# A change to a kernel

A Trainium2 kernel in Tile for eight cores. Each change is traced through the code before it is run; then its result is given, and at the end why.

## The inputs

From the reference program:

~~~python
kernel_name = 'mk_flamingo_gated_d1_seqx_r8_f49a71'
~~~

The reference program's inputs, by name, type and shape, before any split over the cores:

~~~text
x: bfloat16 [32, 64, 128]
ctx_1024: bfloat16 [32, 64, 128]
g_xattn: bfloat16 [1]
g_ffn: bfloat16 [1]
L0_xattn_wq: bfloat16 [128, 128]
L0_xattn_bq: bfloat16 [128]
L0_xattn_wk: bfloat16 [128, 128]
L0_xattn_bk: bfloat16 [128]
L0_xattn_wv: bfloat16 [128, 128]
L0_xattn_bv: bfloat16 [128]
L0_xattn_wo: bfloat16 [128, 128]
L0_xattn_bo: bfloat16 [128]
L0_ffn_Wr: bfloat16 [128, 8]
L0_ffn_br: bfloat16 [8]
L0_ffn_Wg: bfloat16 [8, 128, 512]
L0_ffn_Wu: bfloat16 [8, 128, 512]
L0_ffn_Wd: bfloat16 [8, 512, 128]
~~~

## The kernel

This version passes the check below.

~~~python
from concourse import mybir
BF = mybir.dt.bfloat16
F32 = mybir.dt.float32
ALU = mybir.AluOpType
ACT = mybir.ActivationFunctionType
AX = mybir.AxisListType
ET = mybir.EngineType
E_ = 8
D = 128
H = 512
SCALE = 8 ** -0.5
NEG = -3.0e38
def input_shard_spec():
    mesh = ("core_a", "core_b", "hbm")
    return {"x": (mesh, None, None), "ctx_1024": (mesh, None, None)}
def kernel(tc, ins, outs):
    nc = tc.nc
    out = outs[0]
    V, S, G, T, SP = nc.vector, nc.scalar, nc.gpsimd, nc.tensor, nc.sync
    with tc.sbuf_pool(name="c", bufs=1) as cp, tc.sbuf_pool(name="h", bufs=3) as hp_, tc.psum_pool(
        name="big", bufs=4
    ) as pb, tc.psum_pool(name="pm", bufs=4) as pm, tc.manual_schedule(
        engines={ET.PE, ET.Activation, ET.DVE, ET.Pool}
    ):
        x_sb = cp.tile([128, 2, D], BF, name="x_sb")
        c_sb = cp.tile([128, 2, D], BF, name="c_sb")
        wq = cp.tile([128, D], BF, name="wq")
        wk = cp.tile([128, D], BF, name="wk")
        wv = cp.tile([128, D], BF, name="wv")
        wo = cp.tile([128, D], BF, name="wo")
        bqk = cp.tile([128, 2], BF, name="bqk")
        rows = cp.tile([1, 2, D], BF, name="rows")
        bc = cp.tile([128, 10], BF, name="bc")
        wr_sb = cp.tile([128, E_], BF, name="wr_sb")
        wg = cp.tile([128, E_, H], BF, name="wg")
        wu = cp.tile([128, E_, H], BF, name="wu")
        wd = cp.tile([128, E_, 4, D], BF, name="wd")
        S.preload_act_table_set("natural_log_exp_and_others")
        SP.dma_start(out=x_sb[:], in_=ins["x"].rearrange("(t s) q d -> (s q) t d", t=2))
        SP.dma_start(out=c_sb[:], in_=ins["ctx_1024"].rearrange("(t s) q d -> (s q) t d", t=2))
        SP.dma_start(out=wk[:], in_=ins["L0_xattn_wk"][:, :])
        SP.dma_start(out=wq[:], in_=ins["L0_xattn_wq"][:, :])
        SP.dma_start(out=bqk[:, 1:2], in_=ins["L0_xattn_bk"][:].unsqueeze(1))
        SP.dma_start(out=wv[:], in_=ins["L0_xattn_wv"][:, :])
        SP.dma_start(out=wo[:], in_=ins["L0_xattn_wo"][:, :])
        SP.dma_start(out=wr_sb[:], in_=ins["L0_ffn_Wr"][:, :])
        SP.dma_start(out=rows[0:1, 1, :], in_=ins["L0_xattn_bo"][:].unsqueeze(0))
        SP.dma_start(out=bc[:, 8:9], in_=ins["g_xattn"][:].unsqueeze(0).to_broadcast([128, 1]))
        SP.dma_start(out=bc[:, 9:10], in_=ins["g_ffn"][:].unsqueeze(0).to_broadcast([128, 1]))
        SP.dma_start(out=bc[:, 0:8], in_=ins["L0_ffn_br"][:].unsqueeze(0).to_broadcast([128, 8]))
        def load_w(which, e):
            s = slice(e, e + 2)
            if which == "d":
                SP.dma_start(out=wd[:, s, :, :], in_=ins["L0_ffn_Wd"][s].rearrange("e (p c) d -> p e c d", c=4))
            else:
                dst, src = (wg, "L0_ffn_Wg") if which == "g" else (wu, "L0_ffn_Wu")
                SP.dma_start(out=dst[:, s, :], in_=ins[src][s].rearrange("e d h -> d e h"))
        for w, e in (("g", 0), ("g", 2), ("u", 0), ("g", 4), ("g", 6), ("u", 2), ("d", 0), ("u", 4), ("d", 2), ("u", 6), ("d", 4), ("d", 6)):
            load_w(w, e)
        ident = cp.tile([128, 128], BF, name="ident")
        identf = cp.tile([128, 128], F32, name="identf")
        maskn = cp.tile([128, 64], BF, name="maskn")
        maskt = cp.tile([128, 64], BF, name="maskt")
        id64x = cp.tile([128, 64, 8], BF, name="id64x")
        kmask = cp.tile([128, 8], F32, name="kmask")
        kmx = cp.tile([128, 8, 64], BF, name="kmx")
        blk = cp.tile([128, 128], BF, name="blk")
        ones = cp.tile([1, 128], BF, name="ones")
        om = cp.tile([128, 128], BF, name="om")
        mhalf = cp.tile([128, 1], F32, name="mhalf")
        mone = cp.tile([128, 2], F32, name="mone")
        eps = cp.tile([128, 1], F32, name="eps")
        vx = cp.tile([128, 2, 16, 2, 9], BF, name="vx")
        V.memset(ident[:], 1.0)
        V.memset(maskn[:], 0.0)
        V.memset(maskt[:], 0.0)
        V.memset(mhalf[:], -0.5)
        V.memset(mone[:], -1.0)
        V.memset(eps[:], 1e-5)
        V.memset(blk[:], 0.0)
        V.memset(blk[0:64, 0:64], 1.0)
        V.memset(blk[64:128, 64:128], 1.0)
        V.memset(ones[:], 1.0)
        V.memset(om[:], 1.0 / 128)
        G.affine_select(out=ident[:], in_=ident[:], pattern=[[-1, 128]], compare_op=ALU.is_equal, fill=0.0, base=0, channel_multiplier=1)
        for m, sg_ in ((maskn, 1), (maskt, -1)):
            for h in range(2):
                sl = slice(64 * h, 64 * h + 64)
                G.affine_select(out=m[sl, :], in_=m[sl, :], pattern=[[-sg_, 64]], compare_op=ALU.is_ge, fill=NEG, base=0, channel_multiplier=sg_)
        G.dma_start(out=bqk[:, 0:1], in_=ins["L0_xattn_bq"][:].unsqueeze(1))
        G.dma_start(out=rows[0:1, 0, :], in_=ins["L0_xattn_bv"][:].unsqueeze(0))
        G.memset(vx[:], 0.0)
        for s2 in range(2):
            G.memset(vx[64 * s2 : 64 * s2 + 64, :, :, s2, 8], 1.0)
        V.tensor_tensor(
            out=id64x[:], in0=ident[:, 0:64].unsqueeze(2).to_broadcast([128, 64, 8]),
            in1=ident[:, 64:128].unsqueeze(2).to_broadcast([128, 64, 8]), op=ALU.add,
        )
        V.tensor_reduce(out=kmask[:], in_=ident[:].rearrange("p (r h j) -> p h r j", r=2, j=8), axis=AX.XY, op=ALU.max)
        V.tensor_copy(out=kmx[:], in_=kmask[:].unsqueeze(2).to_broadcast([128, 8, 64]))
        tps = {}
        smat = {}
        stm = {}
        def score_bank(t, b):
            z = pb.tile([128, 8, 64], F32, name=f"s{t}{b}", tag="big")
            T.matmul(out=z[:], lhsT=ident[:], rhs=maskn[:].unsqueeze(1).to_broadcast([128, 8, 64]), start=True, stop=False, skip_group_check=True)
            smat[t, b] = z
        def score_t_bank(t, b):
            z = pb.tile([128, 64, 8], F32, name=f"st{t}{b}", tag="big")
            T.matmul(out=z[:], lhsT=ident[:], rhs=maskt[:].unsqueeze(2).to_broadcast([128, 64, 8]), start=True, stop=False, skip_group_check=True)
            stm[t, b] = z
        xn = cp.tile([128, 2, D], BF, name="xn")
        st = cp.tile([128, 2, 6], F32, name="st")
        mv = cp.tile([128, 2, 2], F32, name="mv")
        rs = cp.tile([128, 2, 1], F32, name="rs")
        wT = cp.tile([128, 3, 128], BF, name="wT")
        woP = cp.tile([128, 2, 128], BF, name="woP")
        cT = cp.tile([128, 2, 128], BF, name="cT")
        xnT = cp.tile([128, 2, 128], BF, name="xnT")
        kb = cp.tile([128, 4, 64], BF, name="kb")
        kbig = cp.tile([128, 4, 8, 64], BF, name="kbig")
        qT = cp.tile([128, 2, 128], BF, name="qT")
        bqkf = cp.tile([128, 2], F32, name="bqkf")
        def ln_sum(t, src, st_, mv_):
            V.bn_stats(out=st_[:, t, :], in_=src)
            V.bn_aggr(out=mv_[:, t, :], in_=st_[:, t, :])
        def rstd_act(t, mv_, rs_):
            S.activation(out=rs_[:, t, :], in_=mv_[:, t, 1:2], func=ACT.Ln, bias=eps[:])
            S.activation(out=rs_[:, t, :], in_=rs_[:, t, :], func=ACT.Exp, scale=-0.5)
        def rstd_pool(t, mv_, rs_):
            V.tensor_scalar(out=rs_[:, t, :], in0=mv_[:, t, 1:2], scalar1=1e-5, scalar2=None, op0=ALU.add)
            G.tensor_tensor(out=rs_[:, t, :], in0=rs_[:, t, :], in1=mhalf[:], op=ALU.pow)
        def w_t(i, w):
            pw = pm.tile([128, 128], BF, name="pw", tag="m")
            T.transpose(out=pw[:], in_=w[:], identity=ident[:])
            if i == 1:
                V.tensor_copy(out=wT[:, i, :], in_=pw[:])
            else:
                S.copy(out=wT[:, i, :], in_=pw[:])
        def wo_t_pe():
            tps["wo"] = pw = pm.tile([128, 2, 128], BF, name="pw", tag="m")
            for h2 in range(2):
                for s2 in range(2):
                    T.transpose(out=pw[64 * s2 : 64 * s2 + 64, h2, :], in_=wo[:, 64 * h2 : 64 * h2 + 64], identity=ident[:])
        def wo_t_cp():
            S.copy(out=woP[:], in_=tps["wo"][:])
        def norm1(t):
            V.tensor_scalar(out=xn[:, t, :], in0=x_sb[:, t, :], scalar1=mv[:, t, 0:1], scalar2=rs[:, t, :], op0=ALU.subtract, op1=ALU.mult)
        def xn_trans(t):
            pxn = pm.tile([128, 128], BF, name="pxn", tag="m")
            T.transpose(out=pxn[:], in_=xn[:, t, :], identity=ident[:])
            if t == 0:
                V.tensor_copy(out=xnT[:, t, :], in_=pxn[:])
            else:
                S.copy(out=xnT[:, t, :], in_=pxn[:])
        def warm(n, big=False):
            pz = (pb if big else pm).tile([128, 512], F32, name="pz", tag="big" if big else "m")
            T.matmul(out=pz[:, 0:n], lhsT=ident[:], rhs=kmx[:].rearrange("p a b -> p (a b)")[:, 0:n], start=True, stop=True)
        def q_proj(t):
            pq = pm.tile([128, 128], F32, name="pq", tag="m")
            T.matmul(out=pq[:], lhsT=wT[:, 1, :], rhs=xnT[:, t, :], start=True, stop=True)
            S.activation(out=qT[:, t, :], in_=pq[:], func=ACT.Identity, bias=bqkf[:, 0:1], scale=SCALE)
        def k_bias(t):
            S.activation(out=kb[:, 2 * t : 2 * t + 2], in_=pk[:, 2 * t : 2 * t + 2], func=ACT.Identity, bias=bqkf[:, 1:2])
        def k_mask(eng, ss):
            n = ss.stop - ss.start
            eng.tensor_tensor(out=kbig[:, ss], in0=kb[:, ss].unsqueeze(2).to_broadcast([128, n, 8, 64]), in1=kmx[:].unsqueeze(1).to_broadcast([128, n, 8, 64]), op=ALU.mult)
        def scores(t, b):
            r = slice(64 * b, 64 * b + 64)
            for s2 in range(2):
                T.matmul(
                    out=smat[t, b][64 * s2 : 64 * s2 + 64], lhsT=qT[r, t, 64 * s2 : 64 * s2 + 64],
                    rhs=kbig[r, 2 * t + s2, :, :], start=False, stop=True, skip_group_check=True,
                )
        def scores_t(t, b, h0=0, h1=8):
            r = slice(64 * b, 64 * b + 64)
            for hs in range(h0, h1):
                for s2 in range(2):
                    T.matmul(
                        out=stm[t, b][64 * s2 : 64 * s2 + 64, :, hs], lhsT=kbig[r, 2 * t + s2, hs, :],
                        rhs=qT[r, t, 64 * s2 : 64 * s2 + 64], start=False, stop=False, skip_group_check=True,
                    )
        score_bank(0, 0)
        score_bank(0, 1)
        score_t_bank(0, 0)
        score_t_bank(0, 1)
        ln_sum(0, x_sb[:, 0, :], st, mv)
        rstd_act(0, mv, rs)
        ln_sum(1, x_sb[:, 1, :], st, mv)
        pc = pm.tile([128, 2, 128], BF, name="pc", tag="m")
        for t in range(2):
            T.transpose(out=pc[:, t, :], in_=c_sb[:, t, :], identity=ident[:])
        V.tensor_copy(out=cT[:], in_=pc[:])
        w_t(0, wk)
        norm1(0)
        warm(384)
        pwq = pm.tile([128, 128], BF, name="pwq", tag="m")
        T.transpose(out=pwq[:], in_=wq[:], identity=ident[:])
        pk = pm.tile([128, 4, 64], F32, name="pk", tag="m")
        T.matmul(out=pk[:], lhsT=wT[:, 0, :], rhs=cT[:].rearrange("p a (b c) -> p (a b) c", c=64), start=True, stop=True)
        V.tensor_copy(out=bqkf[:, 1:2], in_=bqk[:, 1:2])
        V.tensor_copy(out=wT[:, 1, :], in_=pwq[:])
        V.tensor_copy(out=identf[:], in_=ident[:])
        xn_trans(0)
        k_bias(0)
        k_bias(1)
        warm(256)
        G.tensor_scalar(out=bqkf[:, 0:1], in0=bqk[:, 0:1], scalar1=SCALE, scalar2=None, op0=ALU.mult)
        rstd_pool(1, mv, rs)
        k_mask(V, slice(0, 2))
        q_proj(0)
        k_mask(G, slice(3, 4))
        norm1(1)
        scores(0, 0)
        scores(0, 1)
        k_mask(V, slice(2, 3))
        xn_trans(1)
        nmx = cp.tile([128, 2, 2, 8], BF, name="nmx")
        pT = {}
        dgs = {}
        def row_max(t, b):
            V.tensor_reduce(out=nmx[:, t, b, :], in_=smat[t, b][:], axis=AX.X, op=ALU.max, negate=True)
        def max_diag(t, b):
            dgs[t, b] = dg = hp_.tile([128, 64, 8], BF, name="dg")
            V.tensor_tensor(out=dg[:], in0=id64x[:], in1=nmx[:, t, b, :].unsqueeze(1).to_broadcast([128, 64, 8]), op=ALU.mult)
        def sub_exp(t, b):
            T.matmul(out=stm[t, b][:], lhsT=blk[:], rhs=dgs[t, b][:], start=False, stop=True, skip_group_check=True)
            p = cp.tile([128, 8, 64], BF, name=f"p{t}{b}")
            S.activation(out=p[:], in_=stm[t, b][:].rearrange("p a c -> p c a"), func=ACT.Exp)
            pT[t, b] = p
        pos = {}
        def attend(t, b):
            if b == 0:
                pos[t] = pm.tile([128, 8, 2, 9], F32, name="po", tag="m")
            for hs in range(8):
                T.matmul(out=pos[t][64 * b : 64 * b + 64, hs], lhsT=pT[t, b][:, hs, :], rhs=vx[:, t, 8 * b + hs], start=True, stop=True)
        x1 = cp.tile([128, 2, D], F32, name="x1")
        wrc = cp.tile([128, E_], F32, name="wrc")
        ri = cp.tile([128, 2, 8, 2, 1], F32, name="ri")
        on = cp.tile([128, 2, 128], BF, name="on")
        oT = cp.tile([128, 2, 128], BF, name="oT")
        st2 = cp.tile([128, 2, 6], F32, name="st2")
        mv2 = cp.tile([128, 2, 2], F32, name="mv2")
        rs2 = cp.tile([128, 2, 1], F32, name="rs2")
        xn2 = cp.tile([128, 2, D], BF, name="xn2")
        xn2T = cp.tile([128, 2, 128], BF, name="xn2T")
        x1T = cp.tile([128, 2, 128], F32, name="x1T")
        xsT = cp.tile([128, 2, E_, 128], BF, name="xsT")
        lg = cp.tile([128, 2, E_], F32, name="lg")
        m8 = cp.tile([128, 2, 8], F32, name="m8")
        ex = cp.tile([128, 2, E_], F32, name="ex")
        sm = cp.tile([128, 2, 1], F32, name="sm")
        gt = cp.tile([128, 2, E_], BF, name="gt")
        def o_recip(t):
            V.reciprocal(out=ri[:, t], in_=pos[t][:, :, :, 8:9])
        def o_norm(t):
            V.tensor_tensor(
                out=on[:, t].rearrange("p (s h c) -> p h s c", s=2, c=8), in0=pos[t][:, :, :, 0:8],
                in1=ri[:, t].to_broadcast([128, 8, 2, 8]), op=ALU.mult,
            )
        def o_trans_pe(t):
            tps["o", t] = pot = pm.tile([128, 128], BF, name="pot", tag="m")
            T.transpose(out=pot[:], in_=on[:, t, :], identity=ident[:])
        def o_trans_cp(t):
            V.tensor_copy(out=oT[:, t, :], in_=tps["o", t][:])
        def o_trans(t):
            o_trans_pe(t)
            o_trans_cp(t)
        pas = {}
        def o_bias(t):
            pas[t] = pm.tile([128, 128], F32, name="pa", tag="m")
            T.matmul(out=pas[t][:], lhsT=ones[0:1, :], rhs=rows[0:1, 1, :], start=True, stop=False, skip_group_check=True)
        def o_proj(t):
            for h2 in range(2):
                for s2 in range(2):
                    r = slice(64 * s2, 64 * s2 + 64)
                    T.matmul(out=pas[t][r, :], lhsT=oT[r, t, 64 * h2 : 64 * h2 + 64], rhs=woP[r, h2, :], start=False, stop=h2 == 1, skip_group_check=True)
        def add_attn(t):
            pa = pas[t]
            V.scalar_tensor_tensor(out=x1[:, t, :], in0=pa[:], scalar=tg[:, 0:1], in1=x_sb[:, t, :], op0=ALU.mult, op1=ALU.add)
        def x1_trans_pe(t):
            tps["x", t] = px1 = pm.tile([128, 128], F32, name="px1", tag="m")
            T.transpose(out=px1[:], in_=x1[:, t, :], identity=identf[:])
        def x1_trans_cp(t):
            if t == 0:
                V.tensor_copy(out=x1T[:, t, :], in_=tps["x", t][:])
            else:
                S.copy(out=x1T[:, t, :], in_=tps["x", t][:])
        def x1_trans(t):
            x1_trans_pe(t)
            x1_trans_cp(t)
        def norm2(t):
            V.tensor_scalar(out=xn2[:, t, :], in0=x1[:, t, :], scalar1=mv2[:, t, 0:1], scalar2=rs2[:, t, :], op0=ALU.subtract, op1=ALU.mult)
        def xn2_trans_pe(t):
            tps["n", t] = pn2 = pm.tile([128, 128], BF, name="pn2", tag="m")
            T.transpose(out=pn2[:], in_=xn2[:, t, :], identity=ident[:])
        def xn2_trans_cp(t):
            if t == 0:
                V.tensor_copy(out=xn2T[:, t, :], in_=tps["n", t][:])
            else:
                S.copy(out=xn2T[:, t, :], in_=tps["n", t][:])
        def xn2_trans(t):
            xn2_trans_pe(t)
            xn2_trans_cp(t)
        prs = {}
        mk = cp.tile([128, 2, E_], F32, name="mk")
        def logits_bank(t):
            prs[t] = pm.tile([128, E_], F32, name="pr", tag="m")
        def logits(t):
            if t not in prs:
                logits_bank(t)
            T.matmul(out=prs[t][:], lhsT=x1T[:, t, :], rhs=wrc[:], start=True, stop=True)
        def route_l(t):
            V.scalar_tensor_tensor(out=lg[:, t, :], in0=prs[t][:], scalar=rs2[:, t, :], in1=bc[:, 0:8], op0=ALU.mult, op1=ALU.add)
        def route_m0(t):
            V.max(out=m8[:, t, :], in_=lg[:, t, :])
        def route_m1(t):
            V.tensor_scalar(out=sm[:, t, :], in0=m8[:, t, 0:1], scalar1=m8[:, t, 1:2], scalar2=-0.5, op0=ALU.add, op1=ALU.mult)
            S.activation(out=ex[:, t, :], in_=lg[:, t, :], func=ACT.Tanh, bias=sm[:, t, :])
        def route_m2(t):
            V.tensor_scalar(out=mk[:, t, :], in0=lg[:, t, :], scalar1=m8[:, t, 1:2], scalar2=tg[:, 2:3], op0=ALU.is_ge, op1=ALU.mult)
        def route_m(t):
            route_m0(t)
            route_m1(t)
            route_m2(t)
        def route_g(t):
            V.scalar_tensor_tensor(out=gt[:, t, :], in0=ex[:, t, :], scalar=1.0, in1=mk[:, t, :], op0=ALU.add, op1=ALU.mult)
        def gates(t, e0, n):
            es = slice(e0, e0 + n)
            pg = pm.tile([128, 4, 128], F32, name="pg", tag="m")
            for e in range(n):
                T.matmul(out=pg[:, e, :], lhsT=gt[:, t, e0 + e : e0 + e + 1].to_broadcast([128, 128]), rhs=ident[:], start=True, stop=True)
            xb = xn2T[:, t, :].unsqueeze(1).to_broadcast([128, n, 128])
            if t == 0 and e0 < 2:
                V.tensor_tensor(out=xsT[:, t, es, :], in0=pg[:, 0:n], in1=xb, op=ALU.mult)
            else:
                gb = hp_.tile([128, 4, 128], BF, name="gb")
                S.copy(out=gb[:, 0:n], in_=pg[:, 0:n])
                G.tensor_tensor(out=xsT[:, t, es, :], in0=gb[:, 0:n], in1=xb, op=ALU.mult)
        sgs = {}
        hhs = {}
        pys = {}
        every = [cp.tile([64, 8, 2, D], BF, name=f"every{t}") for t in range(2)]
        mine = [cp.tile([128, D], BF, name=f"mine{t}") for t in range(2)]
        def gate_proj(t, e):
            wge = wg[:, e, :].rearrange("p (m c) -> p c m", c=4)
            g = pb.tile([128, 4, 128], F32, name="g", tag="big")
            for c in range(4):
                T.matmul(out=g[:, c, :], lhsT=wge[:, c, :], rhs=xn2T[:, t, :], start=True, stop=True)
            sg = hp_.tile([128, 4, 128], BF, name="sg", bufs=8)
            S.activation(out=sg[:], in_=g[:], func=ACT.Silu)
            sgs[t, e] = sg
        def up_mul(t, e):
            hh = hp_.tile([128, 4, 128], BF, name="hh")
            V.tensor_tensor(out=hh[:], in0=sgs[t, e][:], in1=us[t, e][:], op=ALU.mult)
            hhs[t, e] = hh
        us = {}
        def up_proj(t, e):
            wue = wu[:, e, :].rearrange("p (m c) -> p c m", c=4)
            u = pb.tile([128, 4, 128], F32, name="u", tag="big")
            for c in range(4):
                T.matmul(out=u[:, c, :], lhsT=wue[:, c, :], rhs=xsT[:, t, e, :], start=True, stop=True)
            us[t, e] = u
        def down_proj(t, e):
            if e == 0:
                pys[t] = pm.tile([128, D], F32, name="py", tag="m")
            for c in range(4):
                T.matmul(out=pys[t][:], lhsT=hhs[t, e][:, c, :], rhs=wd[:, e, c, :], start=e == 0 and c == 0, stop=e == E_ - 1 and c == 3)
        row_max(0, 0)
        scores_t(0, 0)
        scores_t(0, 1)
        pwr = pm.tile([128, E_], F32, name="pwr", tag="m")
        T.matmul(out=pwr[:], lhsT=om[:], rhs=wr_sb[:], start=True, stop=True)
        q_proj(1)
        V.tensor_sub(out=wrc[:], in0=wr_sb[:], in1=pwr[:])
        max_diag(0, 0)
        w_t(2, wv)
        pv = pm.tile([128, 2, 128], F32, name="pv", tag="m")
        T.matmul(out=pv[:], lhsT=ones[0:1, :], rhs=rows[0:1, 0:1, :].to_broadcast([1, 2, 128]), start=True, stop=False, skip_group_check=True)
        score_bank(1, 0)
        sub_exp(0, 0)
        tg = cp.tile([128, 3], F32, name="tg")
        row_max(0, 1)
        max_diag(0, 1)
        scores(1, 0)
        for t in range(2):
            T.matmul(out=pv[:, t, :], lhsT=cT[:, t, :], rhs=wT[:, 2, :], start=False, stop=t == 1, skip_group_check=True)
        for s2 in range(2):
            r = slice(64 * s2, 64 * s2 + 64)
            S.copy(out=vx[r, :, :, s2, 0:8], in_=pv[r].rearrange("p t (a c) -> p t a c", c=8))
        score_bank(1, 1)
        wo_t_pe()
        sub_exp(0, 1)
        scores(1, 1)
        row_max(1, 0)
        max_diag(1, 0)
        attend(0, 0)
        score_t_bank(1, 0)
        attend(0, 1)
        row_max(1, 1)
        S.activation(out=tg[:, 0:2], in_=bc[:, 8:10], func=ACT.Exp, scale=2.0)
        G.tensor_scalar(out=tg[:, 0:2], in0=tg[:, 0:2], scalar1=1.0, scalar2=None, op0=ALU.add)
        G.tensor_tensor(out=tg[:, 0:2], in0=tg[:, 0:2], in1=mone[:], op=ALU.pow)
        G.tensor_scalar(out=tg[:, 0:2], in0=tg[:, 0:2], scalar1=-2.0, scalar2=1.0, op0=ALU.mult, op1=ALU.add)
        G.tensor_scalar(out=tg[:, 2:3], in0=tg[:, 1:2], scalar1=0.5, scalar2=None, op0=ALU.mult)
        wo_t_cp()
        scores_t(1, 0)
        o_recip(0)
        o_norm(0)
        sub_exp(1, 0)
        o_bias(0)
        o_trans_pe(0)
        max_diag(1, 1)
        score_t_bank(1, 1)
        o_trans_cp(0)
        o_proj(0)
        scores_t(1, 1)
        sub_exp(1, 1)
        add_attn(0)
        x1_trans_pe(0)
        ln_sum(0, x1[:, 0, :], st2, mv2)
        x1_trans_cp(0)
        rstd_act(0, mv2, rs2)
        S.preload_act_table_set("silu_and_others")
        attend(1, 0)
        warm(512, True)
        logits(0)
        attend(1, 1)
        warm(512, True)
        norm2(0)
        route_l(0)
        xn2_trans_pe(0)
        o_recip(1)
        route_m0(0)
        xn2_trans_cp(0)
        route_m1(0)
        warm(512, True)
        gate_proj(0, 0)
        o_norm(1)
        route_m2(0)
        gate_proj(0, 1)
        o_trans_pe(1)
        route_g(0)
        gate_proj(0, 2)
        o_trans_cp(1)
        gates(0, 0, 2)
        gate_proj(0, 3)
        o_bias(1)
        o_proj(1)
        add_attn(1)
        gates(0, 2, 2)
        up_proj(0, 0)
        up_mul(0, 0)
        up_proj(0, 1)
        ln_sum(1, x1[:, 1, :], st2, mv2)
        rstd_pool(1, mv2, rs2)
        gate_proj(0, 4)
        gates(0, 4, 4)
        up_mul(0, 1)
        x1_trans(1)
        logits_bank(1)
        gate_proj(0, 5)
        down_proj(0, 0)
        up_proj(0, 2)
        up_mul(0, 2)
        logits(1)
        down_proj(0, 1)
        up_proj(0, 3)
        norm2(1)
        route_l(1)
        up_mul(0, 3)
        route_m0(1)
        route_m1(1)
        gate_proj(0, 6)
        down_proj(0, 2)
        up_proj(0, 4)
        xn2_trans(1)
        up_mul(0, 4)
        route_m2(1)
        route_g(1)
        gate_proj(0, 7)
        down_proj(0, 3)
        up_proj(0, 5)
        up_mul(0, 5)
        gates(1, 0, 4)
        gate_proj(1, 0)
        down_proj(0, 4)
        up_proj(0, 6)
        up_mul(0, 6)
        gates(1, 4, 4)
        gate_proj(1, 1)
        down_proj(0, 5)
        up_proj(0, 7)
        up_mul(0, 7)
        gate_proj(1, 2)
        down_proj(0, 6)
        up_proj(1, 0)
        up_mul(1, 0)
        units = [(t, e) for t in range(2) for e in range(E_)]
        with tc.collective(replica_groups=[list(range(8))], shared_outs=[e[:] for e in every], sems=2) as cc:
            def finish(t):
                V.tensor_tensor(out=mine[t][:], in0=pys[t][:], in1=x1[:, t, :], op=ALU.add)
                cc.remote_dma_broadcast_einops(every[t][:], mine[t][:].rearrange_multi_partition("(a b) f -> a b f", b=2), remote_sem=cc.sems[t], repeat="R a b f -> S a R b f")
            for n in range(7, 12):
                gate_proj(*units[n + 4])
                up_proj(*units[n + 2])
                up_mul(*units[n + 2])
                down_proj(*units[n])
                if n == 7:
                    finish(0)
            up_proj(1, 6)
            up_mul(1, 6)
            up_proj(1, 7)
            up_mul(1, 7)
            for n in range(12, 16):
                down_proj(*units[n])
            finish(1)
            for t in range(2):
                cc.wait_inc(cc.sems[t], 16, acquire=[every[t][:]])
        ov = out.rearrange("(r t s) (a b) d -> t (s a) r (b d)", r=8, t=2, b=2)
        for t in range(2):
            SP.dma_start(out=ov[t], in_=every[t][:].rearrange("p r b d -> p r (b d)"))
~~~

## The check

Each version is built for the chip and then run in the instruction-level simulator with its race detector on. The run must end, and the outputs must be finite and agree with the reference within bounds. A version can fail by a data race, a semaphore race, a deadlock, NaN or inf, wrong values, a read of memory that it has not written, or a refusal by the build. The simulator fills memory that was never written with NaN and refuses most reads of bytes that still belong to an earlier tile. Tile gives a tile its slot at its first write; tiles of one tag take their slots in the order in which the code first writes them, while other ready work may be reordered; a deadlock over slots is found when the kernel is built.

## Change 1, to the kernel above

~~~diff
--- before.py
+++ after.py
@@ -103,11 +103,15 @@
         stm = {}
         def score_bank(t, b):
             z = pb.tile([128, 8, 64], F32, name=f"s{t}{b}", tag="big")
-            T.matmul(out=z[:], lhsT=ident[:], rhs=maskn[:].unsqueeze(1).to_broadcast([128, 8, 64]), start=True, stop=False, skip_group_check=True)
+            for s2 in range(2):
+                r = slice(64 * s2, 64 * s2 + 64)
+                T.matmul(out=z[r], lhsT=ident[r, r], rhs=maskn[r].unsqueeze(1).to_broadcast([64, 8, 64]), start=True, stop=False, skip_group_check=True)
             smat[t, b] = z
         def score_t_bank(t, b):
             z = pb.tile([128, 64, 8], F32, name=f"st{t}{b}", tag="big")
-            T.matmul(out=z[:], lhsT=ident[:], rhs=maskt[:].unsqueeze(2).to_broadcast([128, 64, 8]), start=True, stop=False, skip_group_check=True)
+            for s2 in range(2):
+                r = slice(64 * s2, 64 * s2 + 64)
+                T.matmul(out=z[r], lhsT=ident[r, r], rhs=maskt[r].unsqueeze(2).to_broadcast([64, 64, 8]), start=True, stop=False, skip_group_check=True)
             stm[t, b] = z
         xn = cp.tile([128, 2, D], BF, name="xn")
         st = cp.tile([128, 2, 6], F32, name="st")
@@ -224,7 +228,9 @@
             dgs[t, b] = dg = hp_.tile([128, 64, 8], BF, name="dg")
             V.tensor_tensor(out=dg[:], in0=id64x[:], in1=nmx[:, t, b, :].unsqueeze(1).to_broadcast([128, 64, 8]), op=ALU.mult)
         def sub_exp(t, b):
-            T.matmul(out=stm[t, b][:], lhsT=blk[:], rhs=dgs[t, b][:], start=False, stop=True, skip_group_check=True)
+            for s2 in range(2):
+                r = slice(64 * s2, 64 * s2 + 64)
+                T.matmul(out=stm[t, b][r], lhsT=blk[r, r], rhs=dgs[t, b][r], start=False, stop=True, skip_group_check=True)
             p = cp.tile([128, 8, 64], BF, name=f"p{t}{b}")
             S.activation(out=p[:], in_=stm[t, b][:].rearrange("p a c -> p c a"), func=ACT.Exp)
             pT[t, b] = p
~~~

### Trace

1. Hunks, in order.
 - `score_bank`: one 128-row matmul becomes two 64x64 ones, with `r` = 0:64 then 64:128, into halves of the same `big` bank.
 - `score_t_bank`: the same split, with `maskt` and a [64, 64, 8] broadcast.
 - `sub_exp`: the `blk` matmul is split the same way, using `blk[r, r]` and `dgs[t, b][r]`.
 - No tag, slot count, semaphore or tile name changes.

2. Are the operands legal? `ident[r, r]` is [64, 64], so K=64 and M=64. `maskn[r].unsqueeze(1).to_broadcast([64, 8, 64])` is K=64 by 512 columns. `z[r]` covers 64 partitions by 2048 bytes, one whole bank. Starts are at partition 0 or 64. For s2=0 the tile is (row 0, column 0); for s2=1 it is (row 64, column 64). The shapes agree.

3. Does the arithmetic change? `ident[0:64, 64:128]` is zero after `affine_select`, and `blk` is zeroed outside its two 64x64 squares. The dropped products were zeros times finite values (NEG is finite). `maskt[r]` is used with the same local row index. The sums are equal.

4. Does the second `start=True` wipe the first half? By the Trainium skill's PSUM page, a first matmul clears bits over the bank times the 32-partition quadrants written. s2=0 clears quadrants 0 and 1; s2=1 clears quadrants 2 and 3. Both halves get initialized before `scores` or `scores_t` adds with `start=False`. No stale accumulation follows.

5. Can the two halves of one split collide? They sit in different row tiles and may run together, but write quadrants 0-1 and 2-3. The PSUM page measures the collision between row tiles on one bank and one quadrant. The vendor sentence it quotes is stricter, naming the bank alone. On the measured rule the pair is disjoint. `o_proj` also uses (0,0) and (64,64) in `pas[t]`, so a whole-bank rule would already reject the starting version.

6. Can a split matmul meet an earlier writer of the same quadrant from the other row tile? `scores_t(t, b)` uses `r = slice(64 * b, 64 * b + 64)` for both s2 halves. With b=1 the tiles are (64,0) and (64,64); with b=0 they are (0,0) and (0,64). The seed and `sub_exp` use (0,0) and (64,64). Half of each bank therefore receives writes from both row tiles.

7. Seed side, by PE order. `score_bank(0, 0)` through `score_t_bank(0, 1)` are followed by full 128-row transposes, which use every row group. `score_bank(1, 0)` is followed by `sub_exp(0, 0)`, then `scores(1, 0)`. `score_bank(1, 1)` is followed by `wo_t_pe`, with 128 rows. `score_t_bank(1, 0)` is followed by `attend(0, 1)`, with 128 rows; `score_t_bank(1, 1)` by `o_proj(0)`. Other matmuls stand between each seed and its scores.

8. `sub_exp` side. For (0,0), the full-row `pwr` matmul and more stand after `scores_t(0, 1)`. For (0,1), the full-row `wo_t_pe` precedes it. For (1,0), the PE order is `scores_t(1, 0)` and directly `sub_exp(1, 0)`; `o_recip` and `o_norm` are VectorE work. For (1,1), `scores_t(1, 1)` is directly followed by `sub_exp(1, 1)`.

9. The (1,1) edge by hand. The last score writes are hs=7: (64,0) into partitions 0:64, then (64,64) into 64:128, 64 columns each. Next comes `sub_exp` s2=0 on tile (0,0), 512 columns into partitions 0:64 of the same bank. Its row group differs from both predecessors. Its only other operand, `dgs[1, 1]`, comes from `max_diag(1, 1)`, written before `score_t_bank(1, 1)`, so it may be ready already.

10. Does anything order (64,0) before (0,0)? Both are TensorE writes to one PSUM tile, and Tile gives such a pair queue order only, which it says is not enough across row tiles. The TensorE page has matmuls of distinct row groups overlapping about 4 ns apart, and completion in order does not stop overlap. The old 128-row `blk` matmul occupied both row groups; the split removes that. All these tiles are 64x64, one tiling mode, matching the measured collision case.

11. The (1,0) edge has the same shape: (0,64) of hs=7, then (0,0) of `sub_exp`, then (64,64) into partitions 64:128. The intervening 512-column (0,0) does not hold (64,64).

12. Forecast: arithmetic, shapes, flags and slots hold. The leading fault is an unordered pair of row-tile writes in `stm[1, 0]` and `stm[1, 1]`, a PSUM bank conflict met first at `sub_exp(1, 0)`. Whether the race detector models row-tile overlap is not visible, so a pass remains possible.

Verdict before the run: it fails with a data race (chance of passing: 42 in 100).

### Result

The version failed with a data race.

~~~text
concourse.bass_interp.WorkerRaceCondition: Worker process crashed during simulation: 1 (exit code 1), 2 (exit code 1), 3 (exit code 1), 4 (exit code 1), 5 (exit code 1), 6 (exit code 1), 7 (exit code 1), 8 (exit code 1)
Worker 1 raised bass_rust.PsumBankConflict: PSUM bank conflict (core 0): PE WRITE(s10_332) and the earlier PE WRITE(s10_332) both use PSUM bank 0, partitions 64-95, and nothing orders them: the earlier instruction is PE instruction #120 and engine PE is only synchronized with PE instructions through #112. PSUM collision: two Tensor Engine matmuls from different row tiles (stationary operands at SBUF partitions 64 and 0, tiling mode 64x64) write the same PSUM bank quadrant (partitions 64-127 and 64-127) without ordering. The PE array runs different row tiles of one tiling mode concurrently; on  [cut]
Prior Instruction I-334 :  PE Matmult out=[dt.float32@s10_332_set+32768:[[512, 64], [1, 512]]] in=[dt.bfloat16@maskn_148_set+4096:[[64, 64], [0, 8], [1, 64]], dt.bfloat16@ident_146_set+8256:[[128, 64], [1, 64]]] start_tensor_calc=True stop_tensor_calc=False tile_size=(64, 64) tile_position=(64, 64) ldweights=False  layer=timed_kernel
Current Instruction I-344 :  PE Matmult wait:S[Pool_88]>=11 out=[dt.float32@s10_332_set+32768:[[512, 64], [1, 512]]] in=[dt.bfloat16@kbig_201_set+1536:[[2048, 64], [1, 512]], dt.bfloat16@qT_202_set+192:[[256, 64], [1, 64]]] start_tensor_calc=False stop_tensor_calc=True tile_size=(64, 64) tile_position=(0, 64) ldweights=False  update:S[PE_88]++1 layer=timed_kernel
Prior Instruction Traceback:
File "kernel.py", line 386, in kernel
score_bank(1, 0)
File "kernel.py", line 108, in score_bank
T.matmul(out=z[r], lhsT=ident[r, r], rhs=maskn[r].unsqueeze(1).to_broadcast([64, 8, 64]), start=True, stop=False, skip_group_check=True)
Fil
~~~

## Trying a fix

The message names two writes of `s10`: the second half of `score_bank(1, 0)`, instruction #120, at (64, 64), and the second half of `scores(1, 0)`, at (0, 64). Both write partitions 64-127. Only the split `sub_exp(0, 0)`, also 64x64, stands between them. PE is synchronized through #112, by count `q_proj(1)`, which feeds `qT`. Splitting the seed set this off. `score_t_bank(1, 1)` has the same slip. Seeds need the scores' row tile `b`; both halves of `maskn` and `maskt` are alike, so rows `64 * b` can seed either output half. `sub_exp(1, 0)` and `sub_exp(1, 1)` follow `scores_t` directly, but their data fix the rows, so there the full matmul returns. At t=0 `wrc` waits for `pwr` before `max_diag`, which orders them.

~~~diff
--- before.py
+++ after.py
@@ -106,5 +106,6 @@
             for s2 in range(2):
                 r = slice(64 * s2, 64 * s2 + 64)
-                T.matmul(out=z[r], lhsT=ident[r, r], rhs=maskn[r].unsqueeze(1).to_broadcast([64, 8, 64]), start=True, stop=False, skip_group_check=True)
+                k = slice(64 * b, 64 * b + 64)
+                T.matmul(out=z[r], lhsT=ident[k, k], rhs=maskn[k].unsqueeze(1).to_broadcast([64, 8, 64]), start=True, stop=False, skip_group_check=True)
             smat[t, b] = z
         def score_t_bank(t, b):
@@ -112,5 +113,6 @@
             for s2 in range(2):
                 r = slice(64 * s2, 64 * s2 + 64)
-                T.matmul(out=z[r], lhsT=ident[r, r], rhs=maskt[r].unsqueeze(2).to_broadcast([64, 64, 8]), start=True, stop=False, skip_group_check=True)
+                k = slice(64 * b, 64 * b + 64)
+                T.matmul(out=z[r], lhsT=ident[k, k], rhs=maskt[k].unsqueeze(2).to_broadcast([64, 64, 8]), start=True, stop=False, skip_group_check=True)
             stm[t, b] = z
         xn = cp.tile([128, 2, D], BF, name="xn")
@@ -229,6 +231,5 @@
             V.tensor_tensor(out=dg[:], in0=id64x[:], in1=nmx[:, t, b, :].unsqueeze(1).to_broadcast([128, 64, 8]), op=ALU.mult)
         def sub_exp(t, b):
-            for s2 in range(2):
-                r = slice(64 * s2, 64 * s2 + 64)
+            for r in (slice(0, 64), slice(64, 128)) if t == 0 else (slice(0, 128),):
                 T.matmul(out=stm[t, b][r], lhsT=blk[r, r], rhs=dgs[t, b][r], start=False, stop=True, skip_group_check=True)
             p = cp.tile([128, 8, 64], BF, name=f"p{t}{b}")
~~~

Each seed now shares row tile `b` with the scores that add to it, so queue order suffices. The second sub-tile keeps the 128-row `blk` matmul that passed before; the first keeps the split, ordered through `pwr`. Sums, slots and written bits stay as they were. The remaining risk is an unread write from another row tile that the first report hid, or an ordering at t=0 that the detector does not credit. Chance of passing: 88 in 100.

The patched version passed the check.

The run confirms that the patched version has no unordered row-tile pair that the check sees; it was not run on a chip. It cures the fault and gives up only the `sub_exp` split at t=1. No run tested the `score_t_bank` or `sub_exp` hunk alone, so their need is argued, not proven. "Only the split `sub_exp(0, 0)`" is false: the s2=0 half of `scores(1, 0)` also stands between the pair.

## Why change 1 failed

The rule is the message's, and the Trainium skill's PSUM and TensorE pages agree with it: different row tiles of one tiling mode can run concurrently and must not write one bank quadrant unordered. In the starting kernel each seed and each `blk` matmul had 128 rows, so it was no row tile of the 64x64 mode, and these pairs did not exist.

A chip is exposed: the PSUM page measured error 1004 at four or more columns for such an overlap. Whether this pair overlaps in time there is not run.

The trace in hindsight. Steps 6 and 10 decided it: both row tiles write one half of each bank, at t=1 with queue order only.

Step 7's "Other matmuls stand between each seed and its scores" is true but does not clear the seeds, since a 64x64 matmul in between orders nothing across row tiles. False: step 12, "met first at `sub_exp(1, 0)`": it is met at `scores(1, 0)`, in `smat[1, 0]`. Step 9, "Its only other operand": `blk[r, r]` is read too.

The `sub_exp(1, 0)` and `sub_exp(1, 1)` pairs of steps 8 to 11 were not reached by the failing run, and the patched version lacks them. For t=0 step 8 names full-row matmuls in between; the patched version keeps that split and passes, and the order there can rest on the wait for `max_diag`, which follows the `pwr` matmul. The doubt whether the detector models row tiles is settled: it does.

To carry over. When a 128-row matmul is split into 64-row tiles, list every write to each PSUM bank quadrant with its row tile, and between writes from different row tiles of one tiling mode look for a real ordering, such as a wait that covers the earlier matmul, not merely some matmul in between; or keep all of them in one row tile, as the repair does for the seeds.
